# Pacing of the x-row gathers on the GPSIMD queue

A Trainium2 kernel in raw Bass, reviewed for correctness before it was run.

## The reference

~~~python
import numpy as np
import jax
import jax.numpy as jnp
def _softmax(x, axis=-1):
    return jax.nn.softmax(x, axis=axis)
def _gelu(x):
    return jax.nn.gelu(x, approximate=True)
def _silu(x):
    return jax.nn.silu(x)
def _sigmoid(x):
    return jax.nn.sigmoid(x)
def _layernorm(x, axis=-1, eps=1e-05):
    m = jnp.mean(x, axis=axis, keepdims=True)
    v = jnp.var(x, axis=axis, keepdims=True)
    return (x - m) / jnp.sqrt(v + eps)
def _scatter_add(tgt, idx, src, axis=0):
    return tgt.at[idx].add(src)
def _segment_sum(src, seg, n):
    return jax.ops.segment_sum(src, seg, n)
kernel_name = 'mk_gnn_resnorm_d1_gnn_r8_4a25e2'
def setup_inputs(seed: int=0):
    np.random.seed(seed)
    _w = jnp.asarray
    def _rec_inputs():
        import jax
        import jax.numpy as jnp
        _gk = jax.random.key(seed)
        x = -0.0005121 + 1.001 * jax.random.normal(jax.random.fold_in(_gk, 1), (12500, 64), jnp.float32)
        src = jax.random.randint(jax.random.fold_in(_gk, 2), (400000,), 0, 12500, jnp.int32)
        dst = jnp.minimum((12500 * jax.random.uniform(jax.random.fold_in(_gk, 3), (400000,)) ** 2.0).astype(jnp.int32), 99999)
        _o = jnp.argsort(dst, stable=True)
        src = src[_o]
        dst = dst[_o]
        edge_attr_64 = -8.16379e-05 + 0.999858 * jax.random.normal(jax.random.fold_in(_gk, 12), (400000, 64), jnp.float32)
        return (x, src, dst, edge_attr_64)
    x, src, dst, edge_attr_64 = _rec_inputs()
    def _L0_gnn_setup():
        import jax, jax.numpy as jnp
        import numpy as np
        N_NODES = 6250
        N_EDGES = 200000
        HID = 64
        key = jax.random.key(seed)
        ks = jax.random.split(key, 8)
        node_feat = jax.random.normal(ks[0], (N_NODES, HID), dtype=jnp.float32)
        edge_feat = jax.random.normal(ks[1], (N_EDGES, HID), dtype=jnp.float32)
        src = jax.random.randint(ks[2], (N_EDGES,), 0, N_NODES, dtype=jnp.int32)
        dst = jax.random.randint(ks[3], (N_EDGES,), 0, N_NODES, dtype=jnp.int32)
        s1 = 1.0 / np.sqrt(HID)
        s2 = 1.0 / np.sqrt(2 * HID)
        W1 = jax.random.uniform(ks[4], (HID, 2 * HID), jnp.float32, -s1, s1)
        b1 = jax.random.uniform(ks[5], (2 * HID,), jnp.float32, -s1, s1)
        W2 = jax.random.uniform(ks[6], (2 * HID, HID), jnp.float32, -s2, s2)
        b2 = jax.random.uniform(ks[7], (HID,), jnp.float32, -s2, s2)
        return {'node_feat': node_feat, 'edge_feat': edge_feat, 'src': src, 'dst': dst, 'W1': W1, 'b1': b1, 'W2': W2, 'b2': b2}
    _L0_gnn_all = _L0_gnn_setup()
    _L0_gnn_in = {k: v for k, v in _L0_gnn_all.items() if k in ('W1', 'b1', 'W2', 'b2')}
    del _L0_gnn_all
    return {'x': x, 'src': src, 'dst': dst, 'edge_attr_64': edge_attr_64, 'L0_gnn_W1': _L0_gnn_in['W1'], 'L0_gnn_b1': _L0_gnn_in['b1'], 'L0_gnn_W2': _L0_gnn_in['W2'], 'L0_gnn_b2': _L0_gnn_in['b2']}
def reference(x, src, dst, edge_attr_64, L0_gnn_W1, L0_gnn_b1, L0_gnn_W2, L0_gnn_b2):
    import jax
    import jax.numpy as jnp
    def _L0_gnn_ref(node_feat, edge_feat, src, dst, W1, b1, W2, b2):
        import jax, jax.numpy as jnp
        import numpy as np
        N_NODES = 6250
        N_EDGES = 200000
        HID = 64
        msg = node_feat[src] + edge_feat
        agg = jax.ops.segment_sum(msg, dst, num_segments=node_feat.shape[0])
        h = jax.nn.relu(agg @ W1 + b1)
        return h @ W2 + b2
    x = _layernorm(x + _L0_gnn_ref(x, edge_attr_64, src, dst, L0_gnn_W1, L0_gnn_b1, L0_gnn_W2, L0_gnn_b2), axis=-1)
    return x
_drawn_inputs = setup_inputs
def setup_inputs(seed=0):
    import zlib
    import numpy as np
    out = dict(_drawn_inputs(seed))
    spreads = {}
    factors = {'L0_gnn_b1': 3.143}
    for name, (base, spread) in spreads.items():
        noise = np.random.default_rng([zlib.crc32(name.encode()), seed]).standard_normal(out[name].shape)
        drawn = base * np.exp(spread * noise) if base else spread * noise
        out[name] = jnp.asarray(drawn.astype(out[name].dtype))
    for name, factor in factors.items():
        out[name] = (out[name] * factor).astype(out[name].dtype)
    return out
~~~

## The kernel before

This version passed the check below.

Parts that the change does not touch are left out, as marked.

~~~python
import math
import numpy as np
from collections import namedtuple
from contextlib import ExitStack
import concourse.bass as bass
from concourse import mybir
P = 128
LN_EPS = 1e-5
PARTS = 3
TOP = 256
CROWS = 92
SLOT = 12
FINE = 16
RARE = 1e-7
Unit = namedtuple("Unit", "first width nodes block row passes")
Slot = namedtuple("Slot", "group col n width key_cols pieces")
Piece = namedtuple("Piece", "unit at cols opens closes")
def rare_above(mean, cap):
    if mean >= cap:
        return False
    term, total, k = math.exp(-mean + (cap + 1) * math.log(mean) - math.lgamma(cap + 2)), 0.0, cap + 1
    while term > 1e-30:
# ... lines 23 to 25 left out
def plan(n_nodes, n_edges, counted, hi):
# ... lines 27 to 37 left out
    while n < end:
        best = None
        for w, nodes in ((1, 5), (2, 4), (3, 3), (4, 4)):
            ts = [runs(n + k * w, w) for k in range(nodes // w)]
            cost = sum(t * (85 + 86 * w) for t in ts) / nodes
            if best is None or cost < best[0]:
                best = cost, w, nodes, ts
        _, w, nodes, ts = best
# ... lines 46 to 62 left out
    while at < len(passes):
# ... lines 64 to 68 left out
        for k in range(n):
            u, col, _, first, last = passes[at + k]
            if not pieces or pieces[-1].unit != u:
                pieces.append(Piece(u, k, [], first, False))
            pieces[-1].cols.append(col)
# ... lines 74 to 84 left out
def narrow_chunks(n_nodes, n_edges, chunk, wide, most):
    before = lambda n: n_edges * math.sqrt(min(n, n_nodes) / n_nodes)
    count = 0
    while count < most:
# ... lines 89 to 91 left out
        tail = mean - chunk
        if tail <= 0 or math.exp(-tail * tail / (2 * mean)) > RARE:
            break
        count += 1
# ... lines 96 to 100 left out
def timeline(units, slots, groups, gathered, counted):
    cost = [x.n * (67 + 51 * x.width) + 290 for x in slots]
    S, total = len(slots), sum(cost)
    FIRST, LAST = 45.0, 20.0 + 7.35 * gathered + 1.4 * groups
    begin, run = [], 0
    for c in cost:
        begin.append(FIRST + (LAST - FIRST) * run / total)
        run += c
    chunk = (LAST - 20.0) / gathered
    gathers_at = [[] for _ in range(S + 1)]
    s = 0
    for g in range(5 * gathered):
        while s < S and begin[s] < 20.0 + chunk * g / 5:
            s += 1
        gathers_at[s].append(divmod(g, 5))
    pairs = [(20.0 + chunk * (k + 4) + 4.0, "gather", k) for k in range(0, gathered - 1, 2)]
    pairs += [(42.0 + (LAST - 42.0) * (i + 1.) / counted, "count", i) for i in range(0, counted - 1, 2)]
    pairs.sort()
    jobs_at = [[] for _ in range(S + 1)]
    s = 0
    for q in range(0, len(pairs), 2):
        while s < S and begin[s] < pairs[min(q + 1, len(pairs) - 1)][0]:
            s += 1
        for k, (_, kind, i) in enumerate(pairs[q:q + 2], q):
            jobs_at[s] += [(2 * k, kind, i), (2 * k + 1, kind, i + 1)]
    kind, i = ("gather", gathered - 1) if gathered % 2 else ("count", counted - 1)
    jobs_at[S].append((2 * len(pairs), kind, i))
    return gathers_at, jobs_at
def build(nc, x, src, dst, edge_attr, w1, b1, w2, b2, out):
    f32, i32, i16, bf16 = mybir.dt.float32, mybir.dt.int32, mybir.dt.int16, mybir.dt.bfloat16
    f16 = mybir.dt.float16
    ALU, ACT, AX = mybir.AluOpType, mybir.ActivationFunctionType, mybir.AxisListType
    N, D = x.shape
    E = src.shape[0]
    HID = w1.shape[1]
    TILES = 5
    CHUNK = P * TILES
    NCH = E // CHUNK
    ROWS = NCH // TILES
    ROW = TILES * CHUNK
    RT = TILES * TILES
    CCH = CROWS * TILES
    GCH = NCH - CCH
    assert NCH % 2 == 1
    COUNTED = CCH * CHUNK
    assert NCH * CHUNK == E and ROWS * TILES == NCH and ROWS <= P
    SHIFT = 6
    WIN = 1 << SHIFT
    NWIN = -(-N // WIN)
    SLIM = WIN // 2
    NARROW_ROWS = narrow_chunks(N, E, CHUNK, SLIM, CCH) // TILES
    width_of = lambda kind, i: SLIM if kind == "count" and (i | 1) < NARROW_ROWS * TILES else WIN
    HI = -(-N // P)
    LOG_P = P.bit_length() - 1
    FH = 8
    FN = FH * P
    FB = N // FN
    FREST = HI - FB * FH
    LAST = N - (HI - 1) * P
    AGG = max(HI * P, N + WIN)
    assert FB % 2 == 0 and FREST == 2 and FREST * P <= 512
    FINES = ROW // FINE
    CFINE = CROWS * FINES
    UNITS, SLOTS, WINDOWS, RANGES = plan(N, E, COUNTED, HI)
    NU, NS, GROUPS = len(UNITS), len(SLOTS), len(RANGES)
    BLOCKS = UNITS[-1].block + 1
    assert UNITS[-1].first + UNITS[-1].nodes <= N and BLOCKS >= 4 and GROUPS <= P
    SPAN = max(b - a for a, b in RANGES)
    REC = 3 * FINE
    RUN = P // FINE
    PAD = max(0, max(RANGES[r // P][1] + RUN * j + RUN for r, (_, _, j) in enumerate(WINDOWS)) - CFINE)
    assert PAD <= 5 * P
    DENSE = [u for u, x in enumerate(UNITS) if max(x.passes) * P > TOP]
    single = lambda g: len({(w, j) for _, w, j in WINDOWS[g * P:g * P + P]}) == 1 and all(
        n - m == w for (m, w, _), (n, _, _) in zip(WINDOWS[g * P:g * P + P], WINDOWS[g * P + 1:g * P + P]))
    LISTED = next(g for g in range(GROUPS) if all(single(k) for k in range(g, GROUPS)))
    LIST = LISTED * P
    EVEN = [(a, b) for a in range(LISTED, GROUPS) for b in range(a + 1, GROUPS + 1)
            if all(WINDOWS[g * P][:2] == (WINDOWS[a * P][0] + (g - a) * P * WINDOWS[a * P][1], WINDOWS[a * P][1]) for g in range(a, b))
            and (a == LISTED or WINDOWS[a * P][1] != WINDOWS[a * P - 1][1]) and (b == GROUPS or WINDOWS[b * P][1] != WINDOWS[b * P - 1][1])]
    assert [g for a, b in EVEN for g in range(a, b)] == list(range(LISTED, GROUPS)) and LISTED >= 2
    BLOCK_UNITS = [[u for u, x in enumerate(UNITS) if x.block == b] for b in range(BLOCKS)]
    BLOCK_ROWS = [sum(UNITS[u].nodes for u in us) for us in BLOCK_UNITS]
    BLOCK_NODE = [UNITS[us[0]].first for us in BLOCK_UNITS]
    UNIT_END = {p.unit: s for s, x in enumerate(SLOTS) for p in x.pieces if p.closes}
    BLOCK_END = [UNIT_END[us[-1]] for us in BLOCK_UNITS]
    PIECES = [(s, k) for s, x in enumerate(SLOTS) for k in range(len(x.pieces))]
    SLOT_PIECES = [sum(len(x.pieces) for x in SLOTS[:s + 1]) for s in range(NS)]
    UNIT_PIECES = {SLOTS[s].pieces[k].unit: n + 1 for n, (s, k) in enumerate(PIECES)}
    BANKS = 3
    GROUP_FIRST = [next(s for s, x in enumerate(SLOTS) if x.group == g) for g in range(GROUPS)]
    GROUP_LAST = [max(s for s, x in enumerate(SLOTS) if x.group == g) for g in range(GROUPS)]
    GATHERS_AT, JOBS_AT = timeline(UNITS, SLOTS, GROUPS, GCH, CCH)
    PLACE = {(kind, i): place for jobs in JOBS_AT for place, kind, i in jobs}
    at_slots = lambda pairs: {s: [g for t, g in pairs if t == s] for s in {t for t, _ in pairs}}
    EARLY_GROUPS = 2
    later = range(EARLY_GROUPS, GROUPS)
    VISITS = [s for s in range(NS) if JOBS_AT[s]]
    TABLE_AT = {g: max([s for s in VISITS if GROUP_FIRST[g] - 11 < s < GROUP_FIRST[g] - 4] + [max(0, GROUP_FIRST[g] - 11)])
                for g in later}
    SEARCH_LOAD = at_slots([(max(0, TABLE_AT[g] - 13), g) for g in later])
    SEARCH = at_slots([(max(0, TABLE_AT[g] - 6), g) for g in later])
    SUBTRACT = at_slots([(max(0, TABLE_AT[g] - 1), g) for g in later])
    TURN_TABLE = at_slots([(TABLE_AT[g], g) for g in later])
    MULTIPLY, TURN_SUMS, ADD_SUMS = {}, {}, {}
# ... lines 206 to 215 left out
    XC = PARTS * D + 1
    LAG = 4
    assert all(JOBS_AT[s][0][0] % LAG == 0 for s in VISITS)
    OSLOTS = 4
    RING = 3
    TABLES = 3
    GSLOTS, XSLOTS, CSLOTS = 6, 4, 6
# ... lines 223 to 228 left out
    record_dram = nc.dram_tensor("edge_records", (CFINE + PAD, REC), i16, kind="Internal").ap()
    most_dram = nc.dram_tensor("fine_most", (CFINE,), i16, kind="Internal").ap()
    chunk_dram = nc.dram_tensor("chunk_rows", (2, NCH), i32, kind="Internal").ap()
    with ExitStack() as ctx:
        def sb(name, shape, dt=f32):
            return ctx.enter_context(nc.sbuf_tensor(name, shape, dt))
        def sem(name):
            return ctx.enter_context(nc.semaphore(name))
# ... lines 237 to 253 left out
        gmsg = sb("gmsg", [P, GSLOTS * TILES * D])
        xmsg = sb("xmsg", [P, XSLOTS * TILES * D])
        onehot = [sb(f"onehot{s}", [P, 2 * TILES * WIN]) for s in range(OSLOTS)]
        oh_lo = [sb(f"oh_lo{k}", [P, SLOT * P], bf16) for k in range(RING)]
# ... lines 258 to 298 left out
        XH = HI // 2
# ... lines 300 to 311 left out
        counted_ps = ctx.enter_context(nc.psum_tensor("counted_ps", [P, 2048], f32))
# ... lines 313 to 317 left out
        chunk_ps = [ctx.enter_context(nc.psum_tensor(f"chunk_ps{k}", [P, 512], f32)) for k in range(2)]
        sums_ps = ctx.enter_context(nc.psum_tensor("sums_ps", [P, 512], f32))
        turn_ps = ctx.enter_context(nc.psum_tensor("turn_ps", [P, 512], f32))
# ... lines 321 to 336 left out
        agg_zeroed, degrees_zeroed, over_zeroed = sem("agg_zeroed"), sem("degrees_zeroed"), sem("over_zeroed")
        most_in = [sem("most_in0"), sem("most_in1")]
        searched, run_ready = sem("searched"), sem("run_ready")
        records_in = [sem("records_in0"), sem("records_in1")]
        keys_ready, tables_turned, tables_copied = sem("keys_ready"), sem("tables_turned"), sem("tables_copied")
        slot_made, piece_used, iotas_set = sem("slot_made"), sem("piece_used"), sem("iotas_set")
        unit_kept, unit_checked = sem("unit_kept"), sem("unit_checked")
        block_summed, sums_copied, sums_turned = sem("block_summed"), sem("sums_copied"), sem("sums_turned")
        cin = [sem(f"cin{s}") for s in range(CSLOTS)]
        gin = [sem(f"gin{s}") for s in range(GSLOTS)]
        gathered = [sem(f"gathered{s}") for s in range(XSLOTS)]
        mixed = sem("mixed")
        marked, summed, added = sem("marked"), sem("summed"), sem("added")
        signs_made, signs_summed, redo_step, redo_known = (sem("signs_made"), sem("signs_summed"), sem("redo_step"),
                                                           sem("redo_known"))
        redo_in, redo_gathered, redo_marked = sem("redo_in"), sem("redo_gathered"), sem("redo_marked")
        redo_summed, redo_added = sem("redo_summed"), sem("redo_added")
        redo_done, redo_iota = sem("redo_done"), sem("redo_iota")
        x_res_in = [sem("x_res_in0"), sem("x_res_in1")]
        (hid_summed, hid_ready, y_summed, res_ready, tot_ready, cen_ready, sq_ready, var_ready, std_ready, rstd_ready,
         out_ready) = (sem(n) for n in ("hid_summed", "hid_ready", "y_summed", "res_ready", "tot_ready", "cen_ready",
                                        "sq_ready", "var_ready", "std_ready", "rstd_ready", "out_ready"))
        stored = [sem("stored0"), sem("stored1")]
        block = ctx.enter_context(nc.Block())
        in_chunk = lambda a: a.rearrange("t (s p j) -> t s j p", s=TILES, j=TILES)
        TURNED = {"idx": (in_chunk(src_f), [count_ps[0][:, 0:512], count_ps[0][:, 512:1024]], 4),
                  "rel": (in_chunk(rel), chunk_ps, 4)}
        def turns(name):
            _, banks, per = TURNED[name]
            for g, k in enumerate(range(0, RT, per)):
                n = min(per, RT - k)
                yield k, n, banks[g % 2][:, 0:n * ROWS].rearrange("p (k t) -> p k t", k=n)
        NTURNS = {name: len(list(turns(name))) for name in TURNED}
        ADDED = {}
        half_of = lambda key: key[1] % 2 if key[0] == "chunk" else 0
        for s in range(NS + 1):
            for place, _, _ in JOBS_AT[s]:
                if place >= LAG:
                    ADDED["chunk", place - LAG] = len(ADDED) + 1
            if s == NS:
                for place in range(NCH - LAG, NCH):
                    ADDED["chunk", place] = len(ADDED) + 1
            for b in ADD_SUMS.get(s, []):
                ADDED["block", b] = len(ADDED) + 1
        ALL_ADDED = len(ADDED)
        assert ALL_ADDED == NCH + BLOCKS
        ADDED_BEFORE, latest = {}, [0, 0]
        for key, number in ADDED.items():
            ADDED_BEFORE[key], latest[half_of(key)] = latest[half_of(key)], number
        LISTS = 0
        runs_of = []
        for r, (b, w, j) in enumerate(WINDOWS):
            if j == 0:
                t = 1
                while r + t < len(WINDOWS) and WINDOWS[r + t][2] == t:
                    t += 1
                if r >= LIST:
                    break
                if runs_of and runs_of[-1][2:] == (w, t):
                    runs_of[-1] = runs_of[-1][0], runs_of[-1][1] + 1, w, t
                else:
                    runs_of.append((r, 1, w, t))
        NLISTS, EVENS = 2 * len(runs_of), len(EVEN) + 1
        CONSTS = 10
        assert sum(n * t for _, n, _, t in runs_of) == LIST
        @block.sync
        def _(sp):
            for to, of, done in ((src_i, src_v, src_in), (dst_i, dst_v, dst_in)):
                for a, b in in_sixteens(ROWS):
                    sp.dma_start(to[a:b, :], of[a:b, :]).then_inc(done, 16)
            def load_gathered(k):
                s = k % GSLOTS
                sp.dma_start(gmsg[:, s * TILES * D:(s + 1) * TILES * D], edge_v[CCH + k]).then_inc(gin[s], 16)
            def load_counted(i):
                s = i % CSLOTS
                sp.dma_start(cmsg[:, s * TILES * D:(s + 1) * TILES * D], edge_v[i]).then_inc(cin[s], 16)
            def load_most(g):
                a, b = RANGES[g]
                if g >= 2:
                    sp.wait_ge(searched, g - 1)
                sp.dma_start(most_b[g % 2][:, 0:b - a],
                             most_dram[a:b].rearrange("(o n) -> o n", o=1).broadcast_to([P, b - a])).then_inc(most_in[g % 2], 16)
            sp.wait_ge(consts_made, 1)
            sp.dma_start(record_dram[CFINE:CFINE + PAD, :].rearrange("(a b) k -> a (b k)", b=1),
                         pad_out[0:PAD, 0:REC // 2].bitcast(i16)).then_inc(records_out, 16)
            sp.wait_ge(most_made, 1)
            for a, b in in_sixteens(CROWS):
                sp.dma_start(most_dram[a * FINES:b * FINES].rearrange("(t k) -> t k", k=FINES), most[a:b, :]).then_inc(most_out, 16)
            sp.wait_ge(lists_made, NLISTS)
            for k, of in enumerate((node_list, run_list)):
                sp.dma_start(list_i[k], of.rearrange("o (g p) -> o g p", g=LISTED)).then_inc(lists_moved, 16)
            sp.wait_ge(most_out, 32)
            for g in range(EARLY_GROUPS):
                load_most(g)
            for k in range(2):
                load_gathered(k)
                load_counted(k)
            sp.wait_ge(records_made, 2)
            for a, b in in_sixteens(CROWS):
                sp.dma_start(record_dram[a * FINES:b * FINES, :].rearrange("(t b) k -> t (b k)", b=FINES),
                             counts[0][a:b, 0:FINES * REC].bitcast(i16)).then_inc(records_out, 16)
            for k in range(2, GSLOTS):
                load_gathered(k)
            for i in range(2, CSLOTS):
                load_counted(i)
            sp.wait_ge(lists_moved, 32)
            sp.dma_start(x_all[:, 0:(HI - 1) * D].rearrange("p (h f) -> p h f", f=D), x_v).then_inc(x_in, 16)
            sp.wait_ge(x_pad, 1)
            sp.dma_start(x_all[0:LAST, (HI - 1) * D:], x[(HI - 1) * P:, :]).then_inc(x_in, 16)
            for half in range(2):
                sp.dma_start(w1_sb[half * D:(half + 1) * D, :], w1).then_inc(weights_in, 16)
            sp.dma_start(w2_sb[:, :], w2).then_inc(weights_in, 16)
            sp.dma_start(b1_sb[:, :], b1.rearrange("(h o) -> h o", o=1)).then_inc(weights_in, 16)
            sp.dma_start(b2_all[:, :], b2.rearrange("(o f) -> o f", o=1).broadcast_to([P, D])).then_inc(weights_in, 16)
            sp.wait_ge(chunk_made, 2)
            sp.dma_start(chunk_dram.rearrange("k (t s) -> t k s", t=ROWS), chunk_out[:, :, :]).then_inc(chunk_out_done, 16)
            for s in range(NS + 1):
                for g in SEARCH_LOAD.get(s, []):
                    load_most(g)
                for place, kind, i in JOBS_AT[s]:
                    after = i + (GSLOTS if kind == "gather" else CSLOTS)
                    if after < (GCH if kind == "gather" else CCH):
                        sp.wait_ge(summed, place + 1)
                        if kind == "gather":
                            load_gathered(after)
                        else:
                            load_counted(after)
            def load_x(b, k):
                sp.dma_start(x_res[k], x_v[:, bass.ds(within(b * FH, (FB - 1) * FH), FH), :]).then_inc(x_res_in[k], 16)
            sp.wait_ge(block_summed, BLOCKS)
            load_x(0, 0)
            load_x(1, 1)
            sp.wait_ge(redo_known, 1)
            redo = sp.value_load(redo_i[0:1, 0:1], min_val=0, max_val=1)
            sp.wait_ge(chunk_out_done, 16)
            with sp.If(0 < redo):
                for k, row in enumerate((extra_row, least_row)):
                    sp.dma_start(row, chunk_dram[k:k + 1, :]).then_inc(chunk_rows_in, 16)
                with sp.Fori(1, NCH + 1) as after:
                    c = (after - 1).with_bounds(min_val=0, max_val=NCH - 1)
                    sp.wait_ge(redo_done, after)
                    sp.dma_start(gmsg[:, 0:TILES * D], edge_v[c]).then_inc(redo_in, 16)
                    sp.dma_start(idx_redo[:, :], src_c[c]).then_inc(redo_in, 16)
            def store(b, k):
                sp.wait_ge(out_ready, b + 1)
                sp.dma_start(out_v[:, bass.ds(within(b * FH, (FB - 1) * FH), FH), :], outb[k]).then_inc(stored[k], 16)
            with sp.Fori(0, FB - 2, 2) as b:
                for k in range(2):
                    sp.wait_ge(res_ready, b + (k + 1))
                    load_x(b + (k + 2), k)
                    store(b + k, k)
            sp.wait_ge(res_ready, FB - 1)
            sp.dma_start(x_res[0][:, 0, :], x_v[:, HI - 2, :]).then_inc(x_res_in[0], 16)
            sp.dma_start(x_res[0][0:LAST, 1, :], x[(HI - 1) * P:, :]).then_inc(x_res_in[0], 16)
            store(FB - 2, 0)
            store(FB - 1, 1)
            sp.wait_ge(out_ready, FB + 1)
            sp.dma_start(out_v[:, HI - 2, :], outb[0][:, 0, :]).then_inc(stored[0], 16)
            sp.dma_start(out[(HI - 1) * P:, :], outb[0][0:LAST, 1, :]).then_inc(stored[0], 16)
            sp.wait_ge(stored[0], 16 * (FB // 2 + 2))
            sp.wait_ge(stored[1], 16 * (FB // 2))
        @block.gpsimd
        def _(pool):
            nc.gpsimd.memset(pad_out, 1.0e7).then_inc(consts_made, 1)
            nc.gpsimd.memset(ident[:, :], 0.0).then_inc(idents_made, 1)
            pool.wait_ge(idents_made, 1)
            nc.gpsimd.affine_select(out=ident[:, :], in_=ident[:, :], compare_op=ALU.not_equal, fill=1.0, base=0,
                                    pattern=[[-1, P]], channel_multiplier=1).then_inc(idents_made, 1)
            def iota(to, pattern, base, done, by_row=0):
                nc.gpsimd.iota(to, pattern=pattern, base=base, channel_multiplier=by_row,
                               allow_small_or_imprecise_dtypes=True).then_inc(done, 1)
            nc.gpsimd.memset(zeros_b[:, :], 0.0).then_inc(consts_made, 1)
            nc.gpsimd.memset(below_half[:, :], -(P - 1) / (2.0 * P)).then_inc(consts_made, 1)
            iota(iota_row[:, :], [[1, WIN]], 0, consts_made)
            iota(iota_key[:, :], [[1, 4 * HI]], 1, consts_made)
            iota(iota_lo[:, :], [[1, P]], 0, consts_made)
            nc.gpsimd.memset(ones_b[:, :], 1.0).then_inc(consts_made, 1)
            nc.gpsimd.memset(eps[:, :], LN_EPS).then_inc(consts_made, 1)
            nc.gpsimd.memset(less_top[:, :], -float(TOP)).then_inc(consts_made, 1)
            nc.gpsimd.memset(zero[:, :], 0.0).then_inc(consts_made, 1)
            for r, n, w, t in runs_of:
                iota(node_list[:, r:r + n * t], [[w, n], [0, t]], WINDOWS[r][0], lists_made)
                iota(run_list[:, r:r + n * t], [[0, n], [RUN, t]], 0, lists_made)
            for a, b in EVEN:
                iota(node_t[:, a:b], [[P * WINDOWS[a * P][1], b - a]], WINDOWS[a * P][0], evens_made, WINDOWS[a * P][1])
            nc.gpsimd.memset(run_t[:, LISTED:], 0.0).then_inc(evens_made, 1)
            nc.gpsimd.memset(ones_f[:, :], 1.0).then_inc(signs_made, 1)
            nc.gpsimd.memset(signs[:, :], 0.0).then_inc(signs_made, 1)
            nc.gpsimd.memset(degrees[:, :], 0.0).then_inc(degrees_zeroed, 1)
            nc.gpsimd.memset(over[:, len(DENSE):], 0.0).then_inc(over_zeroed, 1)
            nc.gpsimd.memset(x_all[:, (HI - 1) * D:], 0.0).then_inc(x_pad, 1)
            def gather(k, j):
                t = k % XSLOTS
                if k >= XSLOTS and j == 0:
                    pool.wait_ge(mixed, (k - XSLOTS + 1))
                at, of = t * TILES + j, k * TILES + j
                pool.indirect_dma_start(xmsg[:, at * D:(at + 1) * D], None, x,
                                        bass.IndirectOffsetOnAxis(ap=idx_t[:, of:of + 1], axis=0)
                                        ).then_inc(gathered[t], 16)
            def mix(k):
                s, t = k % GSLOTS, k % XSLOTS
                pool.wait_ge(gin[s], 16 * (k // GSLOTS + 1))
                pool.wait_ge(gathered[t], 16 * TILES * (k // XSLOTS + 1))
                to = gmsg[:, s * TILES * D:(s + 1) * TILES * D]
                nc.gpsimd.tensor_tensor(to, to, xmsg[:, t * TILES * D:(t + 1) * TILES * D], ALU.add).then_inc(mixed, 1)
            def load_records(g):
                pool.wait_ge(run_ready, g + 1)
                pool.wait_ge(records_out, 48)
                if g >= 2:
                    pool.wait_ge(tables_turned, g - 1)
                pool.indirect_dma_start(records[g % 2][:, :], None, record_dram,
                                        bass.IndirectOffsetOnAxis(ap=run_at[g % 2][:, 0:1], axis=0)
                                        ).then_inc(records_in[g % 2], 16)
            pool.wait_ge(taken["idx"], NTURNS["idx"])
            for s in range(NS + 1):
                for g in SEARCH.get(s - 3, []):
                    load_records(g)
                for k, j in GATHERS_AT[s]:
                    gather(k, j)
                    if k and j == 2:
                        mix(k - 1)
                    if (k, j) == (2, 4):
                        for g in range(EARLY_GROUPS):
                            load_records(g)
                    if (k, j) == (GCH - 1, TILES - 1):
                        mix(GCH - 1)
            pool.wait_ge(redo_known, 1)
            redo = pool.value_load(redo_i[0:1, 0:1], min_val=0, max_val=1)
            with pool.If(0 < redo):
                nc.gpsimd.iota(win_start, pattern=[[WIN, NWIN]], base=0, channel_multiplier=0,
                               allow_small_or_imprecise_dtypes=True).then_inc(redo_iota, 1)
                with pool.Fori(32, 32 * NCH + 1, 32) as due:
                    pool.wait_ge(consts_made, CONSTS)
                    pool.wait_ge(redo_in, due)
                    for j in range(TILES):
                        pool.indirect_dma_start(gmsg[:, j * D:(j + 1) * D], None, x,
                                                bass.IndirectOffsetOnAxis(ap=idx_redo[:, j:j + 1], axis=0),
                                                compute_op=ALU.add).then_inc(redo_gathered, 16)
            def normalize(b, k, n=FH, first=False):
                pool.wait_ge(rstd_ready, b + 1)
                if not first:
                    pool.wait_ge(stored[k], b * 8 - 8 * k)
                nc.gpsimd.tensor_tensor(outb[k][:, 0:n, :], cen[k][:, 0:n, :],
                                        rstd[k][:, 0:n].unsqueeze(2).broadcast_to([P, n, D]),
                                        ALU.mult).then_inc(out_ready, 1)
            def bias(b, k, n=FH):
                pool.wait_ge(x_res_in[k], b * 8 + (16 - 8 * k) if n == FH else b * 8 + 32)
                nc.gpsimd.tensor_tensor(x_res[k][:, 0:n, :], x_res[k][:, 0:n, :],
                                        b2_all[:, :].unsqueeze(1).broadcast_to([P, n, D]), ALU.add).then_inc(biased, 1)
            pool.wait_ge(weights_in, 80)
            bias(0, 0)
            bias(1, 1)
            bias(2, 0)
            normalize(0, 0, first=True)
            bias(3, 1)
            normalize(1, 1, first=True)
            with pool.Fori(2, FB - 2, 2) as b:
                for k in range(2):
                    bias(b + (k + 2), k)
                    normalize(b + k, k)
            bias(FB, 0, FREST)
            normalize(FB - 2, 0)
            normalize(FB - 1, 1)
            normalize(FB, 0, FREST)
        @block.scalar
        def _(act):
            act.wait_ge(consts_made, CONSTS)
            nc.scalar.copy(lists[:, 3 * ROW:], zeros_b[:, 0:1].broadcast_to([P, AGG - 3 * ROW])).then_inc(agg_zeroed, 1)
            act.wait_ge(src_in, 32)
            nc.scalar.activation(hi, src_i[0:CROWS, :], ACT.Identity, bias=below_half[0:CROWS, 0:1],
                                 scale=1.0 / P).then_inc(src_scaled, 1)
            nc.scalar.copy(src_f, src_i).then_inc(src_copied, 1)
            def part(h, k):
                if k == 0:
                    act.wait_ge(x_in, 32)
                else:
                    act.wait_ge(rest[h], k)
                nc.scalar.copy(x_part(h, k),
                               x_half[h].rearrange("p (h f) -> p h f", h=XH)).then_inc(parted[h][k], 1)
            for g, (k, n, ps) in enumerate(turns("idx")):
                act.wait_ge(turned["idx"], g + 1)
                nc.scalar.copy(idx_t[:, :].rearrange("p (t k) -> p k t", k=RT)[:, k:k + n, :],
                               ps[:, :, CROWS:ROWS]).then_inc(taken["idx"], 1)
            for g, (k, n, ps) in enumerate(turns("rel")):
                act.wait_ge(turned["rel"], g + 1)
                nc.scalar.copy(rel_t[:, :].rearrange("p (t k) -> p k t", k=RT)[:, k:k + n, :], ps).then_inc(taken["rel"], 1)
            act.wait_ge(records_made, 2)
            act.wait_ge(rel_made, 1)
            act.wait_ge(src_copied, 1)
            nc.scalar.copy(lists[:, 0:2 * ROW], zeros_b[:, 0:1].broadcast_to([P, 2 * ROW])).then_inc(agg_zeroed, 1)
            def copy_tables(g):
                act.wait_ge(tables_turned, g + 1)
                if g >= TABLES:
                    act.wait_ge(slot_made, GROUP_LAST[g - TABLES] + 1)
                nc.scalar.activation(tables[g % TABLES][:, :, :], turn_ps[:, 0:2 * P].unsqueeze(2).broadcast_to([P, 2 * P, 2]),
                                     ACT.Relu, bias=zero[:, 0:1]).then_inc(tables_copied, 1)
            for g in range(EARLY_GROUPS):
                copy_tables(g)
            act.wait_ge(most_out, 32)
            act.wait_ge(chunk_made, 2)
            for h in range(2):
                part(h, 0)
            nc.scalar.copy(x_cols[:, :, PARTS * D], ones_b[:, 0:HI]).then_inc(x_ones, 1)
            def keep_unit(u):
                unit = UNITS[u]
                act.wait_ge(piece_used, UNIT_PIECES[u])
                if u == BLOCK_UNITS[unit.block][0]:
                    if unit.block == 0:
                        act.wait_ge(records_out, 48)
                    elif unit.block == 1:
                        for h in range(2):
                            act.wait_ge(parted[h][PARTS - 1], 1)
                    else:
                        act.wait_ge(block_summed, unit.block - 1)
                ps = unit_ps[u % BANKS][:, 0:unit.nodes * HI]
                to = counts[unit.block % 2][:, :].rearrange("p (h r) -> p h r", r=P)[:, :, unit.row:unit.row + unit.nodes]
                nc.scalar.copy(to, ps.rearrange("p (n h) -> p h n", h=HI)).then_inc(unit_kept, 1)
                if u in DENSE:
                    act.wait_ge(unit_kept, u + 1)
                    k = DENSE.index(u)
                    nc.scalar.activation(ps, ps, ACT.Relu, bias=less_top[:, 0:1],
                                         accum_out=over[:, k:k + 1]).then_inc(unit_checked, 1)
            def copy_sums(b):
                n = BLOCK_ROWS[b]
                act.wait_ge(block_summed, b + 1)
                if b >= 1:
                    act.wait_ge(sums_turned, b)
                else:
                    act.wait_ge(degrees_zeroed, 1)
                nc.scalar.copy(degrees[0:n, b:b + 1], sums_ps[0:n, XC - 1:XC])
                nc.scalar.copy(sums[0:n, 0:XC - 1], sums_ps[0:n, 0:XC - 1]).then_inc(sums_copied, 1)
            for s in range(NS + 1):
                for g in TURN_TABLE.get(s, []):
                    copy_tables(g)
                for piece in SLOTS[s].pieces if s < NS else ():
                    if piece.closes:
                        keep_unit(piece.unit)
                if s in (4, 8):
                    k = s // 4
                    for h in range(2):
                        part(h, k)
                for b, _, upto in MULTIPLY.get(s, []):
                    if upto == HI:
                        copy_sums(b)
            act.wait_ge(weights_in, 80)
            def relu(b, k, n=FH, first=False):
                act.wait_ge(hid_summed, b + 1)
                if not first:
                    act.wait_ge(y_summed, b - 1)
                nc.scalar.activation(hid[k][:, 0:n * P], count_ps[k][:, 0:n * P], ACT.Relu,
                                     bias=b1_sb[:, 0:1]).then_inc(hid_ready, 1)
            def square(b, k, n=FH):
                act.wait_ge(cen_ready, b + 1)
                nc.scalar.activation(sq[k][:, 0:n, :], cen[k][:, 0:n, :], ACT.Square).then_inc(sq_ready, 1)
            def root(b, k, n=FH):
                act.wait_ge(var_ready, b + 1)
                nc.scalar.activation(std[k][:, 0:n], var[k][:, 0:n], ACT.Sqrt, bias=eps[:, 0:1],
                                     scale=1.0 / D).then_inc(std_ready, 1)
            relu(0, 0, first=True)
            relu(1, 1, first=True)
            with act.Fori(0, FB - 2, 2) as b:
                for k in range(2):
                    square(b + k, k)
                    relu(b + (k + 2), k)
                    root(b + k, k)
            square(FB - 2, 0)
            relu(FB, 0, FREST)
            root(FB - 2, 0)
            square(FB - 1, 1)
            root(FB - 1, 1)
            square(FB, 0, FREST)
            root(FB, 0, FREST)
        @block.vector
        def _(dve):
            chain = [0]
            def link(ins):
                chain[0] += 1
                ins.then_inc(step, 1)
                dve.wait_ge(step, chain[0])
            fine = lambda a: a.rearrange("t (b e) -> t b e", e=FINE)
            dve.wait_ge(idents_made, 2)
            nc.vector.tensor_copy(ident_h[:, :], ident[:, :]).then_inc(idents_made, 1)
            dve.wait_ge(consts_made, CONSTS)
            nc.vector.tensor_copy(key_pairs, iota_key[:, :].bitcast(f32)).then_inc(iotas_set, 1)
            nc.vector.tensor_copy(lo_pairs, iota_lo[:, :].bitcast(f32)).then_inc(iotas_set, 1)
            nc.vector.tensor_copy(node_ps, iota_row[:, :]).then_inc(iotas_set, 1)
            dve.wait_ge(dst_in, 32)
            nc.vector.tensor_reduce(most[:, :], fine(dst_i), axis=AX.X, op=ALU.max).then_inc(most_made, 1)
            dve.wait_ge(src_scaled, 1)
            link(nc.vector.tensor_scalar(hi, hi, float(3 << 22), float(3 << 22), ALU.add, ALU.subtract))
            nc.vector.scalar_tensor_tensor(out=record_out[:, :, FINE:FINE + FINE // 2].bitcast(f16), in0=fine(hi), scalar=-float(P),
# ... lines 728 to 793 left out
            JOB = {place: (kind, i) for jobs in JOBS_AT for place, kind, i in jobs}
# ... lines 795 to 940 left out
        def _(pe):
            pe.wait_ge(idents_made, 2)
            def turn(name):
                flat, _, _ = TURNED[name]
                for g, (k, n, ps) in enumerate(turns(name)):
                    if g >= 2:
                        pe.wait_ge(taken[name], g - 1)
                    for i in range(n):
                        s, j = divmod(k + i, TILES)
                        tr = nc.tensor.transpose(ps[:, i, :], flat[0:ROWS, s, j, :], ident[0:ROWS, 0:ROWS])
                    tr.then_inc(turned[name], 1)
# ... lines 952 to 1113 left out
INPUTS = ["x", "src", "dst", "edge_attr_64", "L0_gnn_W1", "L0_gnn_b1", "L0_gnn_W2", "L0_gnn_b2"]
def kernel(**inputs):
# ... lines 1116 to 1119 left out
    for name in INPUTS:
        a = np.ascontiguousarray(inputs[name])
        arrays[f"in_{name}"] = a
        args.append(nc.dram_tensor(f"in_{name}", a.shape, mybir.dt.from_np(a.dtype), kind="ExternalInput").ap())
    shape = inputs["x"].shape
    args.append(nc.dram_tensor("out_nodes", shape, mybir.dt.float32, kind="ExternalOutput").ap())
# ... lines 1126 to 1129 left out
~~~

## The change

The GPSIMD engine issues five indirect gathers for each gathered chunk. The change holds each gather back until the gather two places earlier has landed, so that at most two are outstanding on the software descriptor queue. The earlier gather's chunk and column come from `divmod(k * TILES + j - 2, TILES)`. Its completion is read from the `gathered` semaphore of its ring slot, so no new semaphore is needed.

~~~diff
--- before.py
+++ after.py
@@ -528,8 +528,11 @@
             def gather(k, j):
                 t = k % XSLOTS
                 if k >= XSLOTS and j == 0:
                     pool.wait_ge(mixed, (k - XSLOTS + 1))
+                if k or j > 1:
+                    m, i = divmod(k * TILES + j - 2, TILES)
+                    pool.wait_ge(gathered[m % XSLOTS], 16 * (TILES * (m // XSLOTS) + i + 1))
                 at, of = t * TILES + j, k * TILES + j
                 pool.indirect_dma_start(xmsg[:, at * D:(at + 1) * D], None, x,
                                         bass.IndirectOffsetOnAxis(ap=idx_t[:, of:of + 1], axis=0)
                                         ).then_inc(gathered[t], 16)
~~~

## The check

The check is the build for the chip, then a run in the instruction-level simulator with its race detector on. The run must end, and the outputs must be finite and agree with the reference within bounds. The ways it can end:

A. it passes
B. a data race: two accesses to the same memory (SBUF, PSUM or DRAM) that nothing orders, a PSUM bank conflict among them
C. a semaphore race: a wait that different increments can meet, or an increment or clear that is not ordered with a wait and can change what the wait sees
D. deadlock or hang: instructions wait on each other for ever, whether the build finds the cycle, the simulator stops, or the run times out
E. NaN or inf turns up in an output or on the way
F. wrong values: finite, but they differ from the reference by more than the check allows
G. a read of memory that was never written or still holds another tile's data, or an access out of bounds
H. the build refuses the kernel: no space, an operand or instruction that the hardware rules do not allow, or a check of the builder such as low-precision accumulation
I. the chip stops the program with an error

## The review, before the run

The change adds only waits, on the Pool queue and on `gathered[0..3]`. It moves no buffer, shape, dtype or arithmetic, so the risks are liveness and the meaning of each new wait.

**Arithmetic of the target.** Gather (m, i) is increment number `TILES * (m // XSLOTS) + i + 1` on `gathered[m % XSLOTS]`, and each is worth 16. The awaited value is therefore the count through (m, i). For k=0, j=2 it is `gathered[0] >= 16`. For k=1, j=0 it is (0,3), `gathered[0] >= 64`. For k=1, j=1 it is (0,4), `gathered[0] >= 80`. For k=4, j=2 it is `gathered[0] >= 96`. The guard `if k or j > 1` skips exactly the first two gathers. The numbers are right.

**Liveness.** `timeline` emits gathers with `divmod(g, 5)` for rising g and a non-decreasing s. Gather g-2 is thus always issued earlier on the same queue. Its completion depends on no later instruction. `mixed` for k-4 comes from `mix(k - 4)`, issued at (k-3, 2), before it is awaited. No cycle appears. With 625 chunks, 460 counted and 165 gathered, semaphore totals are unchanged.

**Buffers.** `xmsg` slot reuse is still guarded by `pool.wait_ge(mixed, (k - XSLOTS + 1))`. `mix` still waits for `16 * TILES * (k // XSLOTS + 1)`, the full total of its slot's round. The next round on that slot starts only after `mixed`. `idx_t` is guarded by `taken["idx"]`. `load_records` uses its own `records_in` pair. Neither data ordering nor values change.

**What can meet each new wait.** This place deserves the least trust. All five gathers of a chunk increment one semaphore, `.then_inc(gathered[t], 16)`. At k=0, j=2, gathers (0,0) and (0,1) have both been issued and neither is known to be finished. Both add 16 to `gathered[0]`, and the wait asks for 16. Gather (0,1) alone can meet it, as can a mixture of the two gathers' engine completions.

The same holds at j=3 (target 32 of a possible 48), at j=4 (48 of 64), and at j=0 of the next chunk (64 of 80). Only j=1 is exact, because it asks for all 80 of the previous chunk while the other outstanding gather counts on another slot's semaphore. Four of the five waits in each steady chunk are ambiguous.

Issuing both gathers from one queue does not repair this. The Trainium skill's page "DMA: Bandwidth & Descriptors" says a transfer's increment is the sum of up to sixteen independently finishing engines. It adds that two transfers in flight on one semaphore can satisfy an earlier transfer's count too soon, and advises one semaphore per in-flight slot.

The rest of the kernel keeps that discipline. `src_in` is awaited at 32, `records_out` at 48 and `weights_in` at 80, each a complete total. `gin`, `cin`, `most_in` and `records_in` have one transfer outstanding per semaphore. The old `gathered` wait was a complete round. The new lines are the first shown to wait on a partial total with several transfers in flight.

No reader takes its data ordering from the new waits, so an early pass would only loosen the pacing and the output would stay correct. A detector that checks which increments can satisfy a wait would still reject it, first at k=0, j=2. The remaining doubt is whether the detector treats transfers of one Pool queue as completing in order; if so, the version passes.

**Build.** `wait_ge` with Python integers is ordinary, and nothing is allocated.

**Numerics and uninitialised reads.** Untouched.

Chances: A 19%, B 2%, C 74%, D 3%, E 0%, F 1%, G 0%, H 1%, I 0%.

Forecast: C

## The result

The version failed with a semaphore race.

~~~text
SemaphoreRace: Pool (I-1559) waits for semaphore $171 gathered0 >= 16, which can be met by Pool (I-1553) (incremented it to 16) and also by Pool (I-1556) (incremented it to 32): on hardware the wait may pass after either.
~~~

## The repair

A later version passed the same check. Against the failing version:

~~~diff
--- before.py
+++ after.py
@@ -338,19 +338,19 @@
         most_in = [sem("most_in0"), sem("most_in1")]
         searched, run_ready = sem("searched"), sem("run_ready")
         records_in = [sem("records_in0"), sem("records_in1")]
         keys_ready, tables_turned, tables_copied = sem("keys_ready"), sem("tables_turned"), sem("tables_copied")
         slot_made, piece_used, iotas_set = sem("slot_made"), sem("piece_used"), sem("iotas_set")
         unit_kept, unit_checked = sem("unit_kept"), sem("unit_checked")
         block_summed, sums_copied, sums_turned = sem("block_summed"), sem("sums_copied"), sem("sums_turned")
         cin = [sem(f"cin{s}") for s in range(CSLOTS)]
         gin = [sem(f"gin{s}") for s in range(GSLOTS)]
-        gathered = [sem(f"gathered{s}") for s in range(XSLOTS)]
+        gathered = [sem(f"gathered{s}") for s in range(4)]
         mixed = sem("mixed")
         marked, summed, added = sem("marked"), sem("summed"), sem("added")
         signs_made, signs_summed, redo_step, redo_known = (sem("signs_made"), sem("signs_summed"), sem("redo_step"),
                                                            sem("redo_known"))
         redo_in, redo_gathered, redo_marked = sem("redo_in"), sem("redo_gathered"), sem("redo_marked")
         redo_summed, redo_added = sem("redo_summed"), sem("redo_added")
         redo_done, redo_iota = sem("redo_done"), sem("redo_iota")
         x_res_in = [sem("x_res_in0"), sem("x_res_in1")]
         (hid_summed, hid_ready, y_summed, res_ready, tot_ready, cen_ready, sq_ready, var_ready, std_ready, rstd_ready,
@@ -519,33 +519,36 @@
                 iota(run_list[:, r:r + n * t], [[0, n], [RUN, t]], 0, lists_made)
             for a, b in EVEN:
                 iota(node_t[:, a:b], [[P * WINDOWS[a * P][1], b - a]], WINDOWS[a * P][0], evens_made, WINDOWS[a * P][1])
             nc.gpsimd.memset(run_t[:, LISTED:], 0.0).then_inc(evens_made, 1)
             nc.gpsimd.memset(ones_f[:, :], 1.0).then_inc(signs_made, 1)
             nc.gpsimd.memset(signs[:, :], 0.0).then_inc(signs_made, 1)
             nc.gpsimd.memset(degrees[:, :], 0.0).then_inc(degrees_zeroed, 1)
             nc.gpsimd.memset(over[:, len(DENSE):], 0.0).then_inc(over_zeroed, 1)
             nc.gpsimd.memset(x_all[:, (HI - 1) * D:], 0.0).then_inc(x_pad, 1)
+            def landed(n):
+                pool.wait_ge(gathered[n % 4], 16 * (n // 4 + 1))
             def gather(k, j):
                 t = k % XSLOTS
                 if k >= XSLOTS and j == 0:
                     pool.wait_ge(mixed, (k - XSLOTS + 1))
-                if k or j > 1:
-                    m, i = divmod(k * TILES + j - 2, TILES)
-                    pool.wait_ge(gathered[m % XSLOTS], 16 * (TILES * (m // XSLOTS) + i + 1))
                 at, of = t * TILES + j, k * TILES + j
+                if of >= 2:
+                    landed(of - 2)
                 pool.indirect_dma_start(xmsg[:, at * D:(at + 1) * D], None, x,
                                         bass.IndirectOffsetOnAxis(ap=idx_t[:, of:of + 1], axis=0)
-                                        ).then_inc(gathered[t], 16)
+                                        ).then_inc(gathered[of % 4], 16)
             def mix(k):
                 s, t = k % GSLOTS, k % XSLOTS
                 pool.wait_ge(gin[s], 16 * (k // GSLOTS + 1))
-                pool.wait_ge(gathered[t], 16 * TILES * (k // XSLOTS + 1))
+                if k == GCH - 1:
+                    landed(GCH * TILES - 2)
+                    landed(GCH * TILES - 1)
                 to = gmsg[:, s * TILES * D:(s + 1) * TILES * D]
                 nc.gpsimd.tensor_tensor(to, to, xmsg[:, t * TILES * D:(t + 1) * TILES * D], ALU.add).then_inc(mixed, 1)
             def load_records(g):
                 pool.wait_ge(run_ready, g + 1)
                 pool.wait_ge(records_out, 48)
                 if g >= 2:
                     pool.wait_ge(tables_turned, g - 1)
                 pool.indirect_dma_start(records[g % 2][:, :], None, record_dram,
                                         bass.IndirectOffsetOnAxis(ap=run_at[g % 2][:, 0:1], axis=0)
~~~

## Which parts matter

Each of these was run through the same check:

- only the part of the repair at lines 347 to 347 (from `gathered = [sem(f"gathered{s}") for s in range(XSLOTS)]`) of the failing version: failed with a semaphore race, as before
- only the part of the repair at lines 528 to 528 (from `def gather(k, j):`) of the failing version: failed with a semaphore race, as before
- the repair without its part at lines 347 to 347 (from `gathered = [sem(f"gathered{s}") for s in range(XSLOTS)]`) of the failing version: passed the check
- the repair without its part at lines 532 to 538 (from `if k or j > 1:`) of the failing version: failed with a semaphore race, as before
- the repair without its part at lines 542 to 542 (from `pool.wait_ge(gathered[t], 16 * TILES * (k // XSLOTS + 1))`) of the failing version: deadlocked ("DeadlockException: Deadlock detected! / simulate(): machine quiescent with 13 timeline(s) still parked — deadlock: /   core 0 I-1583: parked on SemWait { wait: SyncWait { sync_type: semaphore, id: 171, ant_name: Some("gathered0"), wait_mode: sem_ge_imm, wait_value: Some(80), wait_reg: None }, receive_overhead_ns: 35 }")

## Why

**The fault.** The change made each gather from the third on wait for the one two places earlier, counted on that gather's ring slot's semaphore:

`pool.wait_ge(gathered[m % XSLOTS], 16 * (TILES * (m // XSLOTS) + i + 1))`

All five gathers of a chunk still increment that one semaphore, through `.then_inc(gathered[t], 16)`.

The message can be placed by its number. `gathered0 >= 16` requires m = 0 and i = 0, so `k * TILES + j - 2` is 0 and the waiter stands before gather (0, 2). By then gathers (0, 0) and (0, 1) have been issued on Pool and nothing has waited for either, because `if k or j > 1:` skips them. Each adds 16 to `gathered[0]`. They are the increments to 16 and to 32 that the tool lists as I-1553 and I-1556. Either can carry the semaphore to the awaited value, so the wait does not identify the gather it was computed for.

By the same counting the waits before (k, 3), (k, 4) and (k + 1, 0) are partial totals with two gathers unaccounted for. The run stopped at the first wait, so it shows nothing about these.

**The repair.** Gathers are numbered `of = k * TILES + j`, and each increments `gathered[of % 4]`. From the third on, gather `of` calls `landed(of - 2)`, which waits for `16 * (n // 4 + 1)`. On that semaphore the previous contributor, of - 6, was awaited before gather of - 4 was issued. The next contributor, of + 2, is issued later. Only gather of - 2 can be in flight on it, and the target is the full total issued there. This cures the fault: each wait now has one possible final increment.

The old wait in `mix` had to go as well. Gather (k, 1) waits for number 5k - 1, the last of chunk k - 1, and (k, 0) waits for 5k - 2. `mix(k - 1)` follows gather (k, 2), so its data has landed. The last chunk has no successor, so it gets `landed(GCH * TILES - 2)` and `landed(GCH * TILES - 1)`.

**What the runs of parts show.**

- Without lines 532 to 538 (old wait, new `landed` call, new increment target) the semaphore race remains.
- The `landed` helper alone, at line 528, changes nothing.
- Without the change at line 542 the kernel deadlocks at `gathered0 >= 80`. In Pool order, `mix(0)` comes after gather 7 and before gather 8. By then `gathered[0]` has received only gathers 0 and 4, which is 32. Gathers 8, 12 and 16 would bring it to 80, but they stand behind `mix(0)` on the same queue. Pool waits for its own later instructions.
- Line 347 has no part in it. `XSLOTS` is already 4, and the repair passes without that edit.

**Not settled.** Lines 532 to 538 were run only as one part, so the new increment target and the new wait are not separated. Two semaphores, chosen by `of % 2`, would by the same argument give each wait a single contributor in flight (not run).

## On a chip

On a chip the wait could pass before the gather it names has landed: the Trainium skill's page "DMA: Bandwidth & Descriptors" says that increments of two transfers in flight on one semaphore can fill an earlier transfer's count. By the code the output should still be right, since `mix` waits for the full 80 per round and the slot's next round starts only after `mixed`; only the pacing is weakened. No chip run is shown.

## The review in hindsight

The forecast was right. The deciding step was counting the contributors at the first new wait: "Both add 16 to `gathered[0]`, and the wait asks for 16. Gather (0,1) alone can meet it". It named k=0, j=2 as the first place, which the tool's value of 16 confirms. It also kept this apart from a data race by noting that `mix` still waits for a full round.

One statement was right and can be made more exact: "an early pass would only loosen the pacing". When the first new wait passes, at least 16 of the 32 increments due so far have arrived. The increments still due after the next issue are therefore at most 32, the worth of two gathers. What is lost is which gather has landed, so three may be partly in flight there where two were meant, and by the same count more after the waits before (0, 3), (0, 4) and (1, 0).

The doubt left open, whether transfers of one Pool queue count as completing in order, is answered by the message: the detector does not treat them so here.

## What to carry to other kernels

When a wait is added on a DMA semaphore, list every transfer that can still be in flight on it and compare the awaited value with the total issued so far. If the value is less than that total while two transfers are unaccounted for, either may be the one that meets it, even when both come from one queue. Give each transfer in flight its own semaphore in rotation, so that each wait asks for the full count. When increments move to other semaphores, recompute every remaining wait on the old ones: here one left behind, `gathered0 >= 80`, deadlocked.
